# A change to a kernel

A Trainium2 kernel in raw Bass. Each change is traced through the code before it is run; then its result is given, and at the end why.

## The inputs

The reference program's inputs, by name, type and shape:

~~~text
x: float32 [128, 64, 768]
adj: bool [128, 64, 64]
L0_gnn_Wq: float32 [768, 768]
L0_gnn_bq: float32 [768]
L0_gnn_Wk: float32 [768, 768]
L0_gnn_bk: float32 [768]
L0_gnn_Wv: float32 [768, 768]
L0_gnn_bv: float32 [768]
L0_gnn_Wf: float32 [768, 768]
L0_gnn_bf: float32 [768]
L1_gnn_W: float32 [12, 768, 64]
L1_gnn_b: float32 [64]
L1_gnn_w_src: float32 [12, 64, 1]
L1_gnn_w_dst: float32 [12, 64, 1]
L1_gnn_H_w: float32 [768, 768]
L1_gnn_H_b: float32 [768]
~~~

## The kernel

This version passes the check below. Parts that the changes do not touch are left out, as marked.

~~~python
from contextlib import ExitStack
import concourse.bass as bass
import numpy as np
from concourse import mybir
F32 = mybir.dt.float32
F16 = mybir.dt.float16
BF16 = mybir.dt.bfloat16
U32 = mybir.dt.uint32
U8 = mybir.dt.uint8
ALU = mybir.AluOpType
ACT = mybir.ActivationFunctionType
AX_X = mybir.AxisListType.X
AX_XY = mybir.AxisListType.XY
MAX_OVER_PARTITIONS = bass.bass_isa.ReduceOp.max
P = 128
# ... lines 16 to 20 left out
DMA = 16
# ... lines 22 to 29 left out
WQ, WK, WV, WF, WL, WG = range(6)
BY_LARGEST = (WL,)
# ... lines 32 to 46 left out
def build_two_layer_gnn(nc, x, adj, wq, bq, wk, bk, wv, bv, wf, bf, wl, b1, w_src, w_dst, wg, bg, out):
    G, N, C = x.shape
    KT = C // P
# ... lines 50 to 54 left out
    assert 2 * N == P and KT == H0 and E1 == N
# ... lines 56 to 58 left out
    with ExitStack() as ctx:
        def sb(name, shape, dt=F32):
            return ctx.enter_context(nc.sbuf_tensor(name, shape, dt))
        def sem(name):
            return ctx.enter_context(nc.semaphore(name))
        pair_att = [ctx.enter_context(nc.psum_tensor(f"pair_att{t}", [P, 1024], F32)) for t in range(2)]
        pair_prj = [ctx.enter_context(nc.psum_tensor(f"pair_prj{t}", [P, 1024], F32)) for t in range(2)]
        w_hi = sb("w_hi", [P, 6, KT, C], F16)
        w_lo = sb("w_lo", [P, 6, KT, C], F16)
        bf_row = sb("bf_row", [P, C])
        h_hi = sb("h_hi", [P, T, C], F16)
        bv_col = sb("bv_col", [P, KT])
# ... lines 71 to 74 left out
        bq_col = sb("bq_col", [P, KT])
        bk_col = sb("bk_col", [P, KT])
# ... lines 77 to 90 left out
        to_true = sb("to_true", [P, 1])
# ... lines 92 to 97 left out
        w_undo = sb("w_undo", [P, 8])
# ... lines 99 to 116 left out
        arena = sb("arena", [P, 23 * C + 2 * N])
        def units(first, n):
            return arena[:, first * C:(first + n) * C]
        def tiles(first):
            return units(first, T).rearrange("p (t c) -> p t c", t=T)
        def split(first, shape, **k):
            v = units(first, 2).bitcast(F16)
# ... lines 124 to 127 left out
        ht1_hi, ht1_lo = split(9, "p (k n) -> p k n", k=KT)
# ... lines 129 to 131 left out
        ht0_hi, ht0_lo = split(17, "p (k n) -> p k n", k=KT)
        qt = units(19, 2).rearrange("p (k n) -> p k n", k=KT)
        ct_hi, ct_lo = split(19, "p (t k n) -> p t k n", t=T, k=KT)
        past_qt = 21 * C + N
        kt = arena[:, past_qt:past_qt + 2 * C].rearrange("p (k n) -> p k n", k=KT)
        p0_place = sb("p0_place", [P, C])
        p0 = p0_place[:].rearrange("p (h n) -> p h n", h=T * H0)
        p1_place = sb("p1_place", [P, T * C])
        p1 = p1_place[:].rearrange("p (t a n) -> p t a n", t=T, a=H1)
        vals_hi, vals_lo = [p1_place[:, n * C:(n + 1) * C].bitcast(F16).rearrange("p (t c) -> p t c", t=T)
                            for n in range(2)]
        def halves(place, first, **k):
            return [place[:, first + n * C:first + (n + 1) * C].bitcast(F16).rearrange("p (a n) -> p a n", **k)
                    for n in range(2)]
        pt0 = halves(arena, past_qt, a=T * H0)
        pt1 = [halves(arena, 7 * C, a=H1), halves(p1_place, 0, a=H1)]
        GAPS = H1 + 1
        SPREAD = (GAPS + H1) * N
        def spread(first):
            return [arena[:, first + n * SPREAD // 2:first + (n + 1) * SPREAD // 2].bitcast(F16) for n in range(2)]
        e0 = spread(19 * C)
        e1 = spread(past_qt)
        def blocks(e):
            return e[:, N:].rearrange("p (a z n) -> p a z n", a=H1, z=2)[:, :, 0, :]
        def gaps_in(flat):
            return flat.rearrange("p (s u n) -> p s u n", s=2, u=GAPS + H1)[:, :, 0:GAPS + H1:2, :]
        def gaps(first):
            return gaps_in(arena[:, first:first + SPREAD].bitcast(F16))
        h_lo = rows.rearrange("p t c -> p (t c)").bitcast(F16).rearrange("p (t s c) -> p t s c", t=T, s=2)[:, :, 0, :]
        h_hi_full = h_hi[:].rearrange("p t c -> p (t c)").bitcast(F32)
# ... lines 162 to 168 stand in the diff
        end_e1 = [end_flat[:, n * SPREAD:(n + 1) * SPREAD] for n in range(2)]
        end_pt1 = halves(arena, 17 * C, a=H1)
        end_gate = spent[1][:, 3 * C:5 * C].rearrange("p (t c) -> p t c", t=T)
        end_p = [[v.rearrange("p a n -> p (a n)")[:, 0:C].rearrange("p (a n) -> p a n", a=H1) for v in pt]
                 for pt in (pt1[0], end_pt1)]
        def is_end(g):
            return isinstance(g, int) and g >= GROUPS - 2
        def end_units(n, first):
            return [spent[n][:, u * C:(u + 1) * C] for u in range(first, first + 3)]
        def scratch(t, g):
            if is_end(g):
                return end_units(0, 3 * t) if g == GROUPS - 2 else end_units(1, 6 + 3 * t)
            return s1, s2, s3
        def tanh_scratch(t, g):
            if isinstance(g, int) and g == GROUPS - 1:
                return end_units(0, 6 + 3 * t)
            return s1, s2, s3
        def held(g):
# ... lines 187 to 193 left out
        def context_of(t, g):
            return pair_att[t][:, 512 * g:512 * g + H0 * N].rearrange("p (k n) -> p k n", k=KT)
        LANDED = 2 * T * DMA
        logit_rhs = [s.bitcast(BF16)[:, 0:C] for s in (s2, s3)]
        staging = [s.rearrange("p (k n) -> p k n", k=KT)
# ... lines 199 to 201 left out
        weight_loaded = [[sem(f"weight_loaded{m}_{half}") for half in range(2)] for m in range(6)]
# ... lines 203 to 211 left out
        weight_ready = sem("weight_ready")
# ... lines 213 to 228 left out
        first_lo = sem("first_lo")
# ... lines 230 to 250 left out
        q_psum = sem("q_psum")
        q_ready = sem("q_ready")
        k_psum = sem("k_psum")
        k_ready = sem("k_ready")
# ... lines 255 to 309 left out
        max1_ready = sem("max1_ready")
        shifted1 = sem("shifted1")
        exp1_ready = sem("exp1_ready")
        sum1_ready = sem("sum1_ready")
        rinv1_ready = sem("rinv1_ready")
        rinv1_scaled = sem("rinv1_scaled")
        o_psum = sem("o_psum")
        o_norm = sem("o_norm")
        o_biased = sem("o_biased")
        o_min = sem("o_min")
        h_again = sem("h_again")
        o_exp = sem("o_exp")
        elu_ready = sem("elu_ready")
        diff_ready = sem("diff_ready")
        gated = sem("gated")
        y_ready = sem("y_ready")
        block = ctx.enter_context(nc.Block())
        def columns(half):
# ... lines 328 to 334 stand in the diff
        def made_ready(m, half):
            return LOW_ORDER.index((m, half)) + 1
        def chunk(c):
            return slice(c * P, (c + 1) * P)
        def steps(eng, one):
            def flags(i):
                return [0 <= g < GROUPS for g in (i, i - 1, i - 2, i + 1)]
            for i in (0, 1):
                one(i, *flags(i))
            with eng.Fori(2, GROUPS - 1) as i:
                one(i, True, True, True, True)
            for i in range(GROUPS - 1, GROUPS + 2):
                one(i, *flags(i))
        @block.sync
        def _(sp):
            weights = [wq, wk, wv, wf, wl, wg]
            def load_weight(m):
                w = weights[m].rearrange("(k p) n -> p k n", p=P)
                for half in range(2):
                    sp.dma_start(staging[m][:, :, columns(half)], w[:, :, columns(half)])\
                        .then_inc(weight_loaded[m][half], DMA)
            sp.dma_start(rows[:, 0, :], x_g[0, :, 0, :]).then_inc(rows_early, DMA)
            sp.dma_start(rows[:, 1, :], x_g[0, :, 1, :]).then_inc(rows_loaded, DMA)
            load_weight(WQ)
            sp.dma_start(bv_row, bv.partition_broadcast(P)).then_inc(bv_loaded, DMA)
            for dst, src in ((bq_col, bq), (bk_col, bk)):
                sp.dma_start(dst[:], src).then_inc(columns_loaded, DMA)
            with nc.allow_non_contiguous_dma(reason="one column of 768 values"):
                sp.dma_start(bv_col[:], bv.rearrange("(k p) -> p k", p=P)).then_inc(bv_loaded, DMA)
            load_weight(WK)
            load_weight(WV)
            sp.dma_start(adj_u8[:], adj_g[0]).then_inc(adj_loaded, DMA)
            load_weight(WF)
            sp.dma_start(bf_row[:], bf.partition_broadcast(P)).then_inc(bf_loaded, DMA)
            sp.wait_ge(t_first, 2)
# ... lines 370 to 375 stand in the diff
            for dst, src in ((src_row, w_src), (dst_row, w_dst)):
                sp.dma_start(dst[:], src.rearrange("a e o -> (a e o)").partition_broadcast(P)).then_inc(const_loaded, DMA)
            sp.wait_ge(weight_ready, made_ready(WQ, 1))
            load_weight(WL)
            def transpose_rows(n, part, ht, g):
                after_held(sp, transposes_held, (hi_made, lo_made)[part][n], 2 * g + 2 if n else 2 * g)
                for t in range(T):
                    sp.dma_start_transpose(ht[:, :, t * P:(t + 1) * P], (h_hi, h_lo)[part][:, t, :])\
                        .then_inc(ht_landed[n], DMA)
            def transpose_blocks(pt, e, landed):
                for g in range(2):
                    r = slice(N * g, N * g + N)
                    sp.dma_start_transpose(pt[:, :, r], e[r, (1 - g) * N:(1 - g) * N + 2 * C]).then_inc(landed, DMA)
            def one(i, now, mid, last, nxt):
                j, p = i - 1, i - 2
                first = isinstance(i, int) and i == 0
                tail, final = mid and not now, last and not mid
                def first_probabilities(g, zeroed):
# ... lines 394 to 403 left out
                def store(g, t):
                    after_alone(sp, eye_made, y_ready, 2 * g + t + 1)
                    sp.dma_start(out_g[g, :, t, :], held(g)[:, t, :]).then_inc(out_stored, DMA)
# ... lines 407 to 416 left out
                def load_adjacency():
                    after_alone(sp, eye_made, not_adj_made, i)
                    sp.dma_start(adj_u8[:], adj_g[i]).then_inc(adj_loaded, DMA)
# ... lines 420 to 425 left out
                if mid:
                    if isinstance(j, int) and j == 0:
                        sp.wait_ge(weight_ready, made_ready(WG, 1))
# ... lines 429 to 437 left out
                if now and not first and not second:
                    load_adjacency()
                if nxt and not first:
                    after_alone(sp, eye_made, ht_landed[1], LANDED * (j + 1))
                    sp.dma_start(rows, x_g[i + 1]).then_inc(rows_loaded, DMA)
# ... lines 443 to 445 left out
                if now and mid:
                    after_alone(sp, eye_made, full_made[1], 2 * j + 2)
                    after_alone(sp, eye_made, kept, j + 1)
                    sp.dma_start(x1, x_g[i]).then_inc(x1_loaded, DMA)
                if now and not first:
# ... lines 451 to 456 left out
                    after_held(sp, transposes_held, v_psum, 2 * i + 2)
                    transpose_rows(0, 0, ht0_hi, i + 1)
                    transpose_rows(0, 1, ht0_lo, i + 1)
                if mid:
                    first_probabilities(j, j + 1)
            steps(sp, one)
            sp.wait_ge(out_stored, 2 * DMA * GROUPS)
        @block.tensor
        def _(pe):
            def weight(m, k, part):
                return (w_hi, w_lo)[part][:, m, k, :]
            WIDE_FIRST, NARROW_FIRST = ((0, 512), (512, C)), ((512, C), (0, 512))
            def project_rows(m, lhs, t, pair, done, between=None, pieces=WIDE_FIRST):
                for lo, hi in pieces:
                    for k in range(KT):
                        for n, (a, b) in enumerate(((0, 0), (0, 1), (1, 0))):
                            mm = nc.tensor.matmul(pair[:, lo:hi], lhs(a, k), weight(m, k, b)[:, lo:hi],
                                                  start=(k == 0 and n == 0), stop=(k == KT - 1 and n == 2))
# ... lines 475 to 486 stand in the diff
                for c in range(3):
                    o = (3 * half + c) * P
                    for k in range(KT):
                        for n, (a, b) in enumerate(((0, 0), (0, 1), (1, 0))):
                            mm = nc.tensor.matmul(pair[:, c * 256:(c + 1) * 256], weight(m, k, a)[:, o:o + P],
                                                  (ht0_hi, ht0_lo)[b][:, k, :],
                                                  start=(k == 0 and n == 0), stop=(k == KT - 1 and n == 2))
                mm.then_inc(done, 1)
            def transpose_rows(t, done):
                for k in range(KT):
                    mm = nc.tensor.transpose(pair_prj[t][:, k * P:(k + 1) * P], rows[:, t, k * P:(k + 1) * P], ident[:])
                mm.then_inc(done, 1)
            def attend1(t, g):
                for a in range(H1):
                    c = slice(a * E1, (a + 1) * E1)
                    pt1_hi, pt1_lo = pt1_of(t, g)
                    parts = ((pt1_hi, h1v_hi), (pt1_hi, h1v_lo), (pt1_lo, h1v_hi))
                    for n, (pt, hv) in enumerate(parts):
                        mm = nc.tensor.matmul(pair_att[t][:, c], pt[:, a, :], hv[:, t, c], start=(n == 0), stop=(n == 2))
                mm.then_inc(o_psum, 1)
            def bias_of_values():
                pe.wait_ge(bv_split, 2)
                pe.wait_ge(v_ready, 2)
                pe.wait_ge(weight_ready, made_ready(WF, 1))
                for lo, hi in ((0, 512), (512, C)):
                    for k in range(KT):
                        for n, (a, b) in enumerate(((0, 0), (0, 1), (1, 0))):
                            mm = nc.tensor.matmul(pair_prj[1][:, lo:hi], (bv_hi, bv_lo)[a][:, k, :],
                                                  weight(WF, k, b)[:, lo:hi],
                                                  start=(k == 0 and n == 0), stop=(k == KT - 1 and n == 2))
                mm.then_inc(bv_psum, 1)
# ... lines 518 to 521 left out
            def one(i, now, mid, last, nxt):
                j, p = i - 1, i - 2
                first = isinstance(i, int) and i == 0
                first_mid = isinstance(i, int) and i == 1
                tail, final = mid and not now, last and not mid
                def end_transpose(t):
                    pe.wait_ge(end_full, t + 1)
                    for k in range(KT):
                        mm = nc.tensor.transpose(pair_prj[t][:, k * P:(k + 1) * P], rows[:, t, k * P:(k + 1) * P],
                                                 ident[:])
                    mm.then_inc(end_turned, 1)
                def project_h(t, between=None):
                    if tail:
                        pe.wait_ge(end_lo, t + 1)
                    else:
                        pe.wait_ge(ht_landed[1], LANDED * (j + 1))
                    if now:
                        pe.wait_ge(v_ready, 2 * i + t + 1)
                    project_rows(WL, lambda a, k: (ht1_hi, ht1_lo)[a][:, k, t * P:(t + 1) * P], t,
                                 pair_prj[t], h_psum, between)
                def turn_probabilities():
                    pe.wait_ge(p0_ready, 1)
                    for a in range(T * H0):
                        for g in range(2):
                            r = slice(g * N, (g + 1) * N)
                            mm = nc.tensor.matmul(pair_att[0][r, a * N:(a + 1) * N], p0[r, a, :], ident[r, r], start=True,
                                                  stop=True)
# ... lines 549 to 554 stand in the diff
                                 pair_prj[t], v_psum, between, WIDE_FIRST if between is None else NARROW_FIRST)
                def attend(t):
                    if t == 0:
                        pe.wait_ge(h_ready, 2 * p + 2)
                    pe.wait_ge(pt1_hi_landed[t], GRAPHS * (p + 1))
                    pe.wait_ge(pt1_lo_landed[t], GRAPHS * (p + 1))
                    attend1(t, p)
                def scores():
                    pe.wait_ge(k_ready, 2 * i + 2)
                    for t in range(T):
                        if last:
                            pe.wait_ge(o_norm, 2 * p + t + 1)
                        else:
                            after(pe, ct_ready, 2 * i - 1 + t)
                        for h in range(H0):
                            for g in range(2):
                                nodes = slice(t * P + g * N, t * P + (g + 1) * N)
                                mm = nc.tensor.matmul(pair_att[t][g * N:(g + 1) * N, h * N:(h + 1) * N],
                                                      qt[:, h, nodes], kt[:, h, nodes], start=True, stop=True)
                        mm.then_inc(s_psum, 1)
                def context(t):
                    pe.wait_ge(v_ready, 2 * i + t + 1)
                    if first:
# ... lines 578 to 582 left out
                    for h in range(H0):
                        for n, (v, pt) in enumerate(parts0):
                            for g in range(2):
                                r = slice(g * N, (g + 1) * N)
                                mm = nc.tensor.matmul(pair_att[t][:, 512 * g + h * N:512 * g + (h + 1) * N],
                                                      v[r, t, h * P:(h + 1) * P], pt[r, t * H0 + h, r],
                                                      start=(n == 0), stop=(n == 2))
                    mm.then_inc(ct_psum, 1)
                def project_gate(t, between=None):
                    if first_mid:
                        pe.wait_ge(weight_ready, made_ready(WG, 1))
                    pe.wait_ge(h_ready, 2 * j + t + 1)
                    project_rows(WG, lambda a, k: (ht1_hi, ht1_lo)[a][:, k, t * P:(t + 1) * P], t,
                                 pair_prj[t], g_psum, between, WIDE_FIRST if between is None else NARROW_FIRST)
                def logit_operands():
# ... lines 598 to 601 left out
                    for t in range(T):
                        mm = nc.tensor.matmul(pair_prj[0][:, 512 + t * N:512 + (t + 1) * N],
                                              dst_terms[:, t, :], node_eye[:], start=True, stop=True)
                    mm.then_inc(rhs_psum, 1)
                    for t in range(T):
                        mm = nc.tensor.matmul(pair_prj[0][:, t * P:(t + 1) * P],
                                              parts_place[:, t * 2 * PARTS1:t * 2 * PARTS1 + P], ident_bf[:],
                                              start=True, stop=True)
                    mm.then_inc(lhs_psum, 1)
                def logits():
                    for t in range(T):
                        pe.wait_ge(logit_lhs_ready, j + 1)
                        pe.wait_ge(logit_rhs_ready, 2 * j + t + 1)
                        if now:
# ... lines 616 to 618 left out
                        for lo, hi in ((0, 512), (512, C)):
                            mm = nc.tensor.matmul(pair_att[t][:, lo:hi], logit_lhs[:, t, :],
                                                  logit_rhs[t][:, lo:hi], start=True, stop=True)
                        mm.then_inc(z_psum, 1)
# ... lines 623 to 629 left out
                def end_logits(t):
                    pe.wait_ge(logit_lhs_ready, j + t + 1)
                    pe.wait_ge(logit_rhs_ready, 2 * j + t + 1)
                    for lo, hi in ((0, 512), (512, C)):
                        mm = nc.tensor.matmul(pair_att[t][:, lo:hi], logit_lhs[:, t, :], logit_rhs[t][:, lo:hi],
                                              start=True, stop=True)
                    mm.then_inc(z_psum, 1)
                def end_turn(t):
                    pe.wait_ge(exp1_ready, 2 * j + t + 1)
                    for a in range(H1):
                        for g in range(2):
                            r = slice(g * N, (g + 1) * N)
                            mm = nc.tensor.matmul(pair_att[t][r, a * N:(a + 1) * N], p1[r, t, a, :], ident[r, r],
                                                  start=True, stop=True)
                    mm.then_inc(end_turned, 1)
                def end_attend(t):
# ... lines 646 to 648 left out
                    for a in range(H1):
                        c = slice(a * E1, (a + 1) * E1)
                        for n, (pt, hv) in enumerate(((hi, h1v_hi), (hi, h1v_lo), (lo, h1v_hi))):
                            for g in range(2):
                                r = slice(g * N, (g + 1) * N)
                                mm = nc.tensor.matmul(pair_att[t][r, c], pt[r, a, :], hv[r, t, c], start=(n == 0),
                                                      stop=(n == 2))
                    mm.then_inc(o_psum, 1)
                def project_output(t):
                    pe.wait_ge(ct_ready, 2 * i + t + 1)
                    if first and t == 1:
# ... lines 660 to 663 left out
                    elif mid:
# ... lines 665 to 667 left out
                    project_rows(WF, lambda a, k: (ct_hi, ct_lo)[a][:, t, k, :], t, pair_prj[t], f_psum)
                if tail:
                    end_transpose(0)
                    attend(0)
                    project_h(0, between=lambda: end_transpose(1))
                    attend(1)
                    project_h(1)
                    end_operands(0)
                    project_gate(0, between=lambda: end_logits(0))
                    end_operands(1)
                    project_gate(1, between=lambda: end_logits(1))
                    end_turn(0)
                    end_turn(1)
                    return
                if final:
                    end_attend(0)
                    end_attend(1)
                    return
# ... lines 686 to 693 stand in the diff
                        pe.wait_ge(ht_landed[0], LANDED * i)
                        after(pe, x1_ready, 2 * i - 1)
                        project_columns(WQ, 0, pair_prj[0], q_psum)
                        after(pe, x1_ready, 2 * i)
# ... lines 698 to 714 stand in the diff
                    scores()
                    project_v(0)
                    project_v(1, between=turn_probabilities)
                elif now:
                    project_v(0)
                    scores()
                    project_v(1)
                if mid:
                    if first_mid:
                        pe.wait_ge(weight_ready, made_ready(WL, 1))
                    project_h(0)
                    project_h(1)
                    project_gate(0)
                if now:
                    context(0)
                    context(1)
                if first:
                    bias_of_values()
# ... lines 733 to 735 left out
                if now:
# ... lines 737 to 740 left out
        def _(dve):
# ... lines 742 to 746 left out
            def col(tensor, n):
                return tensor[:, n:n + 1]
# ... lines 749 to 751 left out
            def largest(m, half):
                dve.wait_ge(weight_loaded[m][half], DMA)
                nc.vector.tensor_reduce(w_top[:, m, half:half + 1], staging[m][:, :, columns(half)], AX_XY, ALU.max,
                                        apply_absolute_value=True).then_inc(weight_top[m], 1)
            def scale_weight(m):
                dve.wait_ge(weight_all, m + 1)
                scale(nc.vector.tensor_tensor(col(w_pow, m), w_all[:, m, 0:1], w_all[:, m, 1:2],
                                              ALU.max if m in BY_LARGEST else ALU.add))
                power_of_two(col(w_pow, m), col(w_pow, m))
                scale(nc.vector.reciprocal(col(w_rec, m), col(w_pow, m)))
                nc.vector.tensor_scalar(col(w_scale, m), col(w_rec, m), W_TOP, None, ALU.mult).then_inc(weight_scaled, 1)
                undo = 1.0 / W_TOP if m == WF else 1.0 / (W_TOP * HN)
                scale(nc.vector.tensor_scalar(col(w_undo, m), col(w_pow, m), undo, None, ALU.mult))
                if m == WL:
                    scale(nc.vector.tensor_scalar(col(w_undo, 7), col(w_undo, WL), 1.0 / (HV * P_TOP), None, ALU.mult))
            def split_bias_of_values():
                dve.wait_ge(bv_loaded, 2 * DMA)
                scale(nc.vector.tensor_reduce(col(w_pow, 6), bv_row, AX_X, ALU.max, apply_absolute_value=True))
                power_of_two(col(w_pow, 6), col(w_pow, 6))
                scale(nc.vector.reciprocal(col(w_rec, 6), col(w_pow, 6)))
                scale(nc.vector.tensor_scalar(col(bv_scale, 0), col(w_rec, 6), B_TOP, None, ALU.mult))
                scale(nc.vector.tensor_scalar(col(bv_scale, 1), col(w_pow, 6), 1.0 / B_TOP, None, ALU.mult))
                across = bv_col[:].unsqueeze(2).broadcast_to([P, KT, P])
                nc.vector.tensor_scalar(bv_hi, across, col(bv_scale, 0), None, ALU.mult).then_inc(bv_split, 1)
                dve.wait_ge(bv_split, 1)
                nc.vector.scalar_tensor_tensor(bv_lo, across, col(bv_scale, 0), bv_hi, ALU.mult,
                                               ALU.subtract).then_inc(bv_split, 1)
            def undo_with_values():
                scale(nc.vector.tensor_tensor(col(w_undo, 6), col(w_undo, WF), col(bv_scale, 1), ALU.mult))
                scale(nc.vector.tensor_scalar(col(w_pow, 7), col(w_pow, WV), 1.0 / (VS * W_TOP * HN), None, ALU.mult))
                scale(nc.vector.tensor_tensor(col(w_undo, WF), col(w_undo, WF), col(w_pow, 7), ALU.mult))
            def low_weight(m, half):
                dve.wait_ge(weight_hi, made_high(m, half))
                nc.vector.scalar_tensor_tensor(w_lo[:, m, :, columns(half)], staging[m][:, :, columns(half)],
                                               col(w_scale, m), w_hi[:, m, :, columns(half)],
                                               ALU.mult, ALU.subtract).then_inc(weight_ready, 1)
# ... lines 788 to 824 left out
            def biased_columns(half, pair, dst, bias, undo, ready):
                nc.vector.scalar_tensor_tensor(
                    dst[:, 3 * half:3 * half + 3, :], pair[:, 0:C].rearrange("p (c n) -> p c n", c=3), undo,
                    bias[:, 3 * half:3 * half + 3].unsqueeze(2).broadcast_to([P, 3, 2 * P]),
                    ALU.mult, ALU.add).then_inc(ready, 1)
            def p1_low(t, g):
# ... lines 831 to 833 left out
                elif not is_end(g):
                    dve.wait_ge(pt1_lo_landed[0], GRAPHS * (g + 1))
                elif g == GROUPS - 1:
# ... lines 837 to 840 left out
            def sum_and_invert(t, g):
# ... lines 842 to 847 left out
                nc.vector.tensor_scalar(rinv1[:, t, :], rinv1[:, t, :], col(w_undo, 7), None, ALU.mult)\
# ... lines 849 to 902 left out
            dve.wait_ge(rows_early, DMA)
            first_variance(0)
            dve.wait_ge(rows_loaded, DMA)
# ... lines 906 to 908 left out
            largest(WQ, 1)
            split_bias_of_values()
            scale_weight(WQ)
            dve.wait_ge(first_hi, 1)
            nc.vector.tensor_tensor(ht0_lo, ht_first, ht0_hi, ALU.subtract).then_inc(first_lo, 1)
            largest(WK, 1)
            dve.wait_ge(columns_loaded, 2 * DMA)
            def one(i, now, mid, last, nxt):
                j, p = i - 1, i - 2
                first = isinstance(i, int) and i == 0
                tail, final = mid and not now, last and not mid
                def h_low(t):
                    dve.wait_ge(th_ready, 2 * j + t + 1)
                    nc.vector.scalar_tensor_tensor(h1v_lo[:, t, :], pair_prj[t][:, 0:C], HV, h1v_hi[:, t, :],
# ... lines 923 to 928 left out
                def low_values(t):
                    dve.wait_ge(v_hi_ready, 2 * i + t + 1)
                    nc.vector.scalar_tensor_tensor(vals_lo[:, t, :], pair_prj[t][:, 0:C], VS, vals_hi[:, t, :],
                                                   ALU.mult, ALU.subtract).then_inc(v_ready, 1)
                def scaled_scores():
                    dve.wait_ge(adj_loaded, DMA * (i + 1))
# ... lines 935 to 978 left out
                def h_low(t):
                    dve.wait_ge(h_hi_ready, 2 * j + t + 1)
                    nc.vector.scalar_tensor_tensor(h1v_lo[:, t, :], pair_prj[t][:, 0:C], HV, h1v_hi[:, t, :],
                                                   ALU.mult, ALU.subtract).then_inc(h_ready, 1)
                def context_low(t):
                    dve.wait_ge(ct_hi_ready, 2 * i + t + 1)
                    for g in range(2):
                        lo = nc.vector.scalar_tensor_tensor(ct_lo[:, t, :, g * N:(g + 1) * N], context_of(t, g), 1.0 / P_TOP,
                                                            ct_hi[:, t, :, g * N:(g + 1) * N], ALU.mult, ALU.subtract)
                    lo.then_inc(ct_ready, 1)
                def keep_x1(t):
                    dve.wait_ge(bf_added, 2 * i + t + 1)
                    dve.wait_ge(f_psum, 2 * i + t + 1)
                    nc.vector.scalar_tensor_tensor(x1[:, t, :], pair_prj[t][:, 0:C], col(w_undo, WF), x1[:, t, :],
                                                   ALU.mult, ALU.add).then_inc(x1_ready, 1)
                def gate_argument(t):
                    dve.wait_ge(g_psum, 2 * j + t + 1)
                    nc.vector.scalar_tensor_tensor(gate_of(j)[:, t, :], pair_prj[t][:, 0:C], col(w_undo, WG),
# ... lines 997 to 1011 left out
                def spread_over_heads(t):
                    dve.wait_ge(rhs_psum, j + 1)
                    nc.vector.tensor_tensor(
                        logit_rhs[t].rearrange("p (a n) -> p a n", a=H1),
                        pair_prj[0][:, 512 + t * N:512 + (t + 1) * N].unsqueeze(1).broadcast_to([P, H1, N]),
# ... lines 1017 to 1054 left out
                                              neg_l1[:].unsqueeze(2).broadcast_to([P, H1, N])).then_inc(masked1, 1)
                def end_probabilities_low(t):
                    dve.wait_ge(end_hi, T + t + 1)
                    hi, lo = end_p[t]
                    nc.vector.scalar_tensor_tensor(lo, heads1(pair_att[t][:, 0:C]), P_TOP, hi, ALU.mult, ALU.subtract)\
                        .then_inc(end_lo, 1)
                def shift1(t):
                    n = 2 * j + t + 1
                    dve.wait_ge(masked1, n)
                    nc.vector.tensor_reduce(max1[:, t, :], p1[:, t], AX_X, ALU.max).then_inc(max1_ready, 1)
                    dve.wait_ge(max1_ready, n)
                    nc.vector.tensor_tensor(p1[:, t], p1[:, t], max1[:, t, :].unsqueeze(2).broadcast_to([P, H1, N]),
                                            ALU.subtract).then_inc(shifted1, 1)
                def fold_bias():
                    dve.wait_ge(bf_loaded, DMA)
                    dve.wait_ge(bv_psum, 1)
                    nc.vector.scalar_tensor_tensor(bf_row[:], pair_prj[1][:, 0:C], col(w_undo, 6), bf_row[:],
                                                   ALU.mult, ALU.add).then_inc(bf_folded, 1)
                if first:
# ... lines 1074 to 1100 stand in the diff
                    dve.wait_ge(rows_loaded, 2 * DMA)
                    variance(0, rows, 1)
                    context_low(0)
                    context_low(1)
                    offset(0, 1)
                    fold_bias()
                    low_part(0, 0, 1)
                    low_part(0, 1, 2)
                    keep_x1(0)
                    largest(WL, 0)
                    largest(WL, 1)
                    keep_x1(1)
                    scale_weight(WL)
                    nc.vector.tensor_scalar(not_adj[:], adj_u8[:], -1.0, 1.0, ALU.mult, ALU.add)\
                        .then_inc(not_adj_made, 1)
                    scale_weight(WG)
                    return
                def end_variance(t):
# ... lines 1119 to 1132 left out
                def end_low(t):
                    dve.wait_ge(end_hi, t + 1)
                    nc.vector.tensor_tensor(ht1_lo[:, :, t * P:(t + 1) * P],
                                            pair_prj[t][:, 0:C].rearrange("p (k n) -> p k n", k=KT),
# ... lines 1137 to 1190 left out
                if now:
                    dve.wait_ge(q_psum, 2 * i + 1)
                    biased_columns(0, pair_prj[0], qt, bq_col, col(w_undo, WQ), q_ready)
                if isinstance(i, int) and i == 1:
                    low_weight(WL, 0)
# ... lines 1196 to 1200 left out
                if now:
                    dve.wait_ge(q_psum, 2 * i + 2)
                    biased_columns(1, pair_prj[1], qt, bq_col, col(w_undo, WQ), q_ready)
                if isinstance(i, int) and i == 1:
                    low_weight(WL, 1)
# ... lines 1206 to 1208 left out
                if now:
                    dve.wait_ge(k_psum, 2 * i + 1)
# ... lines 1211 to 1213 left out
                    biased_columns(0, pair_prj[0], kt, bk_col, col(w_undo, WK), k_ready)
                if isinstance(i, int) and i == 1:
                    low_weight(WG, 0)
# ... lines 1217 to 1219 left out
                if now:
                    dve.wait_ge(k_psum, 2 * i + 2)
                    biased_columns(1, pair_prj[1], kt, bk_col, col(w_undo, WK), k_ready)
                if isinstance(i, int) and i == 1:
                    low_weight(WG, 1)
# ... lines 1225 to 1227 left out
                if nxt and not second:
                    dve.wait_ge(rows_loaded, DMA * (i + 2))
# ... lines 1230 to 1234 left out
                if now:
# ... lines 1236 to 1241 left out
                if second:
                    dve.wait_ge(rows_loaded, DMA * (i + 2))
# ... lines 1244 to 1259 left out
                if now:
# ... lines 1261 to 1263 left out
                if now:
# ... lines 1265 to 1281 left out
                elif now:
# ... lines 1283 to 1289 left out
                if now:
# ... lines 1291 to 1295 left out
        def _(act):
            def magnitudes(m, half):
                act.wait_ge(weight_loaded[m][half], DMA)
                nc.scalar.activation(w_hi[:, m, :, columns(half)], staging[m][:, :, columns(half)], ACT.Abs,
                                     accum_out=w_top[:, m, half:half + 1]).then_inc(weight_top[m], 1)
            def high_weight(m, half):
                act.wait_ge(weight_scaled, m + 1)
                nc.scalar.activation(w_hi[:, m, :, columns(half)], staging[m][:, :, columns(half)], ACT.Copy,
                                     scale=w_scale[:, m:m + 1]).then_inc(weight_hi, 1)
# ... lines 1305 to 1312 left out
            def p1_high(t, g):
# ... lines 1314 to 1317 left out
                elif t == 1:
# ... lines 1319 to 1343 left out
            for t in range(T):
                act.wait_ge(t_first, t + 1)
                nc.scalar.activation(ht_first[:, :, t * P:(t + 1) * P],
                                     pair_prj[t][:, 0:C].rearrange("p (k n) -> p k n", k=KT), ACT.Copy)\
                    .then_inc(first_whole, 1)
            magnitudes(WQ, 0)
            act.wait_ge(first_whole, 2)
            nc.scalar.activation(ht0_hi, ht_first, ACT.Copy).then_inc(first_hi, 1)
            magnitudes(WK, 0)
            high_weight(WQ, 0)
            high_weight(WQ, 1)
            high_weight(WK, 0)
            magnitudes(WV, 0)
            high_weight(WK, 1)
            for half in range(2):
                magnitudes(WF, half)
            for half in range(2):
                high_weight(WV, half)
            def one(i, now, mid, last, nxt):
                j, p = i - 1, i - 2
                first = isinstance(i, int) and i == 0
                tail, final = mid and not now, last and not mid
                def high_values(t):
                    act.wait_ge(v_psum, 2 * i + t + 1)
                    nc.scalar.activation(vals_hi[:, t, :], pair_prj[t][:, 0:C], ACT.Copy, scale=VS)\
                        .then_inc(v_hi_ready, 1)
                def h_tanh(t):
# ... lines 1371 to 1373 left out
                    elif t == 0:
# ... lines 1375 to 1377 left out
                    nc.scalar.activation(tanh_scratch(t, j)[0], pair_prj[t][:, 0:C], ACT.Tanh, scale=w_undo[:, WL:WL + 1])\
                        .then_inc(th_ready, 1)
                def h_high(t):
                    if tail:
                        act.wait_ge(o_psum, 2 * p + t + 1)
                    nc.scalar.activation(h1v_hi[:, t, :], pair_prj[t][:, 0:C], ACT.Copy, scale=HV)\
# ... lines 1384 to 1397 left out
                def logit_left():
                    act.wait_ge(lhs_psum, j + 1)
                    nc.scalar.activation(logit_lhs[0:PARTS1].rearrange("p t n -> p (t n)"),
                                         pair_prj[0][0:PARTS1, 0:T * P], ACT.Copy).then_inc(logit_lhs_ready, 1)
# ... lines 1402 to 1413 left out
                def end_high(t):
                    act.wait_ge(end_turned, t + 1)
                    nc.scalar.activation(ht1_hi[:, :, t * P:(t + 1) * P],
                                         pair_prj[t][:, 0:C].rearrange("p (k n) -> p k n", k=KT), ACT.Copy)\
# ... lines 1418 to 1449 left out
                    output_exp(1, p)
                    return
                if last:
                    p1_high(1, p)
                if mid:
                    act.wait_ge(shift_ready[1], j + 1)
                    act.wait_ge(ht_landed[0], LANDED * i)
                    normalise(1, x1)
                if last:
                    output_parts(0, p)
                    output_parts(1, p)
                if now and not first:
                    high_values(0)
                second = isinstance(i, int) and i == 1
                def normalise_next():
                    act.wait_ge(shift_ready[0], i + 2)
                    act.wait_ge(ht_landed[1], LANDED * (j + 1))
                    normalise(0, rows)
# ... lines 1468 to 1477 stand in the diff
                        r = slice(g * N, (g + 1) * N)
                        nc.scalar.activation(pt0[0][r, :, r],
                                             pair_att[0][r, 0:C].rearrange("p (a n) -> p a n", n=N), ACT.Copy, scale=P_TOP)\
                            .then_inc(pt0_hi_made, 1)
                    high_values(1)
                elif now:
                    act.wait_ge(s_psum, 2 * i + 2)
                    nc.scalar.activation(gaps(19 * C), zero[:].unsqueeze(2).unsqueeze(3).broadcast_to([P, 2, GAPS, N]),
                                         ACT.Copy).then_inc(p0_gaps, 1)
                    act.wait_ge(shifted0, i + 1)
                    nc.scalar.activation(p0, p0, ACT.Exp).then_inc(exp0_ready, 1)
                    high_values(1)
                    act.wait_ge(p0_ready, i + 1)
                    nc.scalar.activation(blocks(e0[0]), p0, ACT.Copy, scale=P_TOP).then_inc(p0_hi_made, 1)
                if second:
                    act.wait_ge(weight_ready, made_ready(WG, 1))
                if mid:
                    h_parts(0)
# ... lines 1496 to 1499 left out
                if now:
                    context_high(0)
                    context_high(1)
                if first:
                    act.wait_ge(shift_ready[0], 2)
                    normalise(0, rows)
                    act.wait_ge(weight_ready, made_ready(WF, 1))
                    for half in range(2):
                        magnitudes(WG, half)
                if mid:
# ... lines 1510 to 1516 left out
                    if now and not nxt:
# ... lines 1518 to 1520 left out
                if first:
                    for m in (WL, WG):
                        for half in range(2):
                            high_weight(m, half)
            steps(act, one)
        @block.gpsimd
        def _(pool):
# ... lines 1528 to 1535 left out
            nc.gpsimd.memset(to_true[:], 1.0 / HN).then_inc(const_made, 1)
# ... lines 1537 to 1555 left out
            for m in (WQ, WK, WV, WF):
# ... lines 1557 to 1559 left out
            pool.wait_ge(const_loaded, 4 * DMA)
            def one(i, now, mid, last, nxt):
                j, p = i - 1, i - 2
                first = isinstance(i, int) and i == 0
                tail, final = mid and not now, last and not mid
# ... lines 1565 to 1577 left out
                def keep_scales():
                    pool.wait_ge(h_again, 2 * p + 2)
                    pool.wait_ge(tile_shift, T + 1)
                    both = to_true[:].broadcast_to([P, T])
                    nc.gpsimd.tensor_tensor(keep_rstd[:], rstd[1][:], both, ALU.mult)
                    nc.gpsimd.tensor_tensor(keep_shift[:], shift[1][:], both, ALU.mult).then_inc(kept, 1)
                def keep_copy():
                    after(pool, out_stored, 2 * DMA * j)
                    after(pool, full_made[1], 2 * j + 2)
                    both = to_true[:].broadcast_to([P, T])
# ... lines 1588 to 1590 left out
                def products(t):
# ... lines 1592 to 1595 left out
                    elif not tail:
# ... lines 1597 to 1633 left out
                if second:
                    pool.wait_ge(weight_ready, made_ready(WG, 1))
# ... lines 1636 to 1640 left out
                if nxt and not first:
# ... lines 1642 to 1654 left out
                if now:
                    pool.wait_ge(x1_loaded, DMA * (i + 1))
                    if first:
# ... lines 1658 to 1660 left out
                if now and not nxt:
                    end_power(0)
                if first:
                    top_weight(WL)
                    top_weight(WG)
# ... lines 1666 to 1684 left out
~~~

## The check

Each version is built for the chip and then run in the instruction-level simulator with its race detector on. The run must end, and the outputs must be finite and agree with the reference within bounds. A version can fail by a data race, a semaphore race, a deadlock, NaN or inf, wrong values, a read of memory that it has not written, or a refusal by the build. The simulator fills memory that was never written with NaN and refuses most reads of bytes that still belong to an earlier tile.

## Change 1, to the kernel above

~~~diff
--- before.py
+++ after.py
@@ -162,7 +162,7 @@
         bv_row = h_hi_full
         bv_hi, bv_lo = [units(12, 1).bitcast(F16)[:, n * C:(n + 1) * C].rearrange("p (k n) -> p k n", k=KT)
                         for n in range(2)]
-        ht_first = kt
+        ht_first = p1_place[:].rearrange("p (k n) -> p k n", k=KT)
         late_hi, late_lo = [w[:, WL:WG + 1].rearrange("p m k n -> p (m k n)").bitcast(F32) for w in (w_hi, w_lo)]
         spent = [w[:, WQ:WF + 1].rearrange("p m k n -> p (m k n)").bitcast(F32) for w in (w_hi, w_lo)]
         end_flat = w_lo[:, WQ].rearrange("p k n -> p (k n)")[:, 0:2 * SPREAD]
@@ -328,7 +328,7 @@
             return slice(half * (C // 2), (half + 1) * (C // 2))
         GRAPHS = 2 * DMA
         HIGH_ORDER = [(m, half) for m in (WQ, WK, WV, WF, WL, WG) for half in range(2)]
-        LOW_ORDER = [(WK, 0), (WK, 1), (WQ, 0), (WV, 0), (WV, 1), (WF, 0), (WF, 1), (WQ, 1), (WL, 0), (WL, 1), (WG, 0),
+        LOW_ORDER = [(WK, 0), (WK, 1), (WV, 0), (WV, 1), (WQ, 0), (WF, 0), (WF, 1), (WQ, 1), (WL, 0), (WL, 1), (WG, 0),
                      (WG, 1)]
         def made_high(m, half):
             return HIGH_ORDER.index((m, half)) + 1
@@ -370,6 +370,7 @@
             sp.dma_start(rows, x_g[1]).then_inc(rows_loaded, DMA)
             sp.dma_start(x1, x_g[0]).then_inc(x1_loaded, DMA)
             sp.wait_ge(weight_ready, made_ready(WK, 1))
+            sp.wait_ge(k_psum, 2)
             load_weight(WG)
             for dst, src in ((bg_row[:], bg), (b1_row[:], b1)):
                 sp.dma_start(dst, src.partition_broadcast(P)).then_inc(const_loaded, DMA)
@@ -475,12 +476,12 @@
                     if between is not None and (lo, hi) == pieces[0]:
                         between()
                 mm.then_inc(done, 1)
-            def first_columns(half, pair, done):
-                pe.wait_ge(weight_loaded[WQ][half], DMA)
+            def first_columns(m, half, pair, done):
+                pe.wait_ge(weight_loaded[m][half], DMA)
                 for c in range(3):
                     o = (3 * half + c) * P
                     for k in range(KT):
-                        mm = nc.tensor.matmul(pair[:, c * 256:(c + 1) * 256], staging[WQ][:, k, o:o + P],
+                        mm = nc.tensor.matmul(pair[:, c * 256:(c + 1) * 256], staging[m][:, k, o:o + P],
                                               ht_first[:, k, :], start=(k == 0), stop=(k == KT - 1))
                 mm.then_inc(done, 1)
             def project_columns(m, half, pair, done):
@@ -549,6 +550,7 @@
                     mm.then_inc(p0_turned, 1)
                 def project_v(t, between=None):
                     if first:
+                        pe.wait_ge(first_lo, 1)
                         pe.wait_ge(weight_ready, made_ready(WV, 1))
                     pe.wait_ge(k_ready, 2 * i + t + 1)
                     project_rows(WV, lambda a, k: (ht0_hi, ht0_lo)[a][:, k, t * P:(t + 1) * P], t,
@@ -686,8 +688,8 @@
                 if now:
                     if first:
                         pe.wait_ge(first_whole, 2)
-                        first_columns(0, pair_prj[0], q_psum)
-                        first_columns(1, pair_prj[1], q_psum)
+                        first_columns(WQ, 0, pair_prj[0], q_psum)
+                        first_columns(WQ, 1, pair_prj[1], q_psum)
                     else:
                         if first_mid:
                             pe.wait_ge(weight_ready, made_ready(WQ, 1))
@@ -698,17 +700,18 @@
                         project_columns(WQ, 1, pair_prj[1], q_psum)
                 if last:
                     attend(0)
-                if now:
-                    if first:
-                        pe.wait_ge(first_lo, 1)
-                        pe.wait_ge(weight_ready, made_ready(WK, 0))
+                if first:
+                    pe.wait_ge(q_ready, 1)
+                    first_columns(WK, 0, pair_prj[0], k_psum)
+                elif now:
                     pe.wait_ge(q_ready, 2 * i + 1)
                     project_columns(WK, 0, pair_prj[0], k_psum)
                 if last:
                     attend(1)
-                if now:
-                    if first:
-                        pe.wait_ge(weight_ready, made_ready(WK, 1))
+                if first:
+                    pe.wait_ge(q_ready, 2)
+                    first_columns(WK, 1, pair_prj[1], k_psum)
+                elif now:
                     pe.wait_ge(q_ready, 2 * i + 2)
                     project_columns(WK, 1, pair_prj[1], k_psum)
                 if first:
@@ -1074,27 +1077,27 @@
                     dve.wait_ge(q_psum, 1)
                     biased_columns(0, pair_prj[0], qt, bq_col, col(to_true, 0), q_ready)
                     scale_weight(WK)
-                    low_weight(WK, 0)
                     largest(WV, 1)
-                    low_weight(WK, 1)
                     dve.wait_ge(q_psum, 2)
                     biased_columns(1, pair_prj[1], qt, bq_col, col(to_true, 0), q_ready)
+                    low_weight(WK, 0)
+                    scale_weight(WV)
+                    low_weight(WK, 1)
                     dve.wait_ge(k_psum, 1)
-                    biased_columns(0, pair_prj[0], kt, bk_col, col(w_undo, WK), k_ready)
-                    scale_weight(WV)
+                    biased_columns(0, pair_prj[0], kt, bk_col, col(to_true, 0), k_ready)
+                    low_weight(WV, 0)
+                    low_weight(WV, 1)
+                    scale_weight(WF)
                     low_weight(WQ, 0)
-                    low_weight(WV, 0)
                     dve.wait_ge(k_psum, 2)
-                    biased_columns(1, pair_prj[1], kt, bk_col, col(w_undo, WK), k_ready)
-                    low_weight(WV, 1)
+                    biased_columns(1, pair_prj[1], kt, bk_col, col(to_true, 0), k_ready)
                     scaled_scores()
                     shift0()
-                    scale_weight(WF)
+                    low_weight(WF, 0)
                     normal0()
-                    low_weight(WF, 0)
+                    low_weight(WF, 1)
                     low_values(0)
                     turned_low()
-                    low_weight(WF, 1)
                     low_values(1)
                     undo_with_values()
                     low_weight(WQ, 1)
@@ -1468,10 +1471,10 @@
                 if nxt and not first and not second:
                     normalise_next()
                 if first:
+                    high_weight(WF, 0)
+                    high_weight(WF, 1)
                     act.wait_ge(shifted0, 1)
                     nc.scalar.activation(p0, p0, ACT.Exp).then_inc(exp0_ready, 1)
-                    high_weight(WF, 0)
-                    high_weight(WF, 1)
                     high_values(0)
                     act.wait_ge(p0_turned, 1)
                     for g in range(2):
~~~

### Trace

1. The diff in order.
 - `ht_first` moves from `kt` (arena, from `past_qt`) to `p1_place`.
 - `LOW_ORDER` puts (WV,0),(WV,1) before (WQ,0).
 - SP adds `sp.wait_ge(k_psum, 2)` before `load_weight(WG)`.
 - `first_columns` takes `m`.
 - `project_v` gains a wait on `first_lo` when `first`.
 - In step 0, PE computes K from raw `staging[WK]` into `pair_prj[0]` and `pair_prj[1]`, and drops the waits on WK's halves.
 - DVE reorders its first block and undoes K with `col(to_true, 0)`.
 - ACT makes WF's high halves before the first `Exp`.

2. Size and shape of `ht_first`. `p1_place` is [P, T*C] with T*C = 2*768 = 1536 fp32. The view needs KT*2P = 6*256 = 1536. It fills the place exactly and keeps the shape that `kt` had, with fp32 operands for the same matmul form as WQ.

3. Does anything else touch `p1_place` while `ht_first` lives? `vals_hi`, `vals_lo`, `p1` and `pt1[1]` share it. ACT writes `ht_first` after `t_first`; its readers are ACT (`first_hi`), DVE (`first_lo`) and PE (WQ, WK columns). The first later printed writer is `high_values(0)`, which waits for `v_psum >= 1`. PE raises that in `project_v(0)`, after both WK calls in program order, and matmuls complete in order by the Trainium skill's page "TensorE: Matmul & The Clock Gate". The DVE read is covered because `project_v` now waits `first_lo >= 1`, and DVE itself waited `first_hi` first. `vals_lo` follows through `v_hi_ready`. The writer is behind all three readers. Left-out helpers such as `first_variance` could use the place as scratch, but `ht_first` holds transposes of rows already scaled by HN (the undo is `1.0 / HN`), so the variance comes before them.

4. Who writes `kt` now? `biased_columns(0, pair_prj[0], kt, ...)` after `k_psum >= 1`, while PE may be running `first_columns(WK, 1)`. With the old alias this would overwrite an operand; with the move PE reads `p1_place` and `staging[WK]` only, so there is no overlap.

5. Lifetime of `staging[WK]`. PE now reads it until `k_psum` = 2. DVE's `low_weight(WK, 1)` raises `weight_ready` to 2, possibly before PE finishes, and SP's WG load follows. If WG lands on WK's place (the list is left out), the old wait alone would race. The new wait for `k_psum` at 2 needs both WK calls finished. WL loads after `weight_ready` 8, later in the same SP queue. That closes the reuse.

6. PSUM use. PE waits `q_ready` 1 before K into `pair_prj[0]` and 2 before `pair_prj[1]`. `project_v(0)` waits `k_ready` 1 and `project_v(1)` waits 2. Column chunks are 256 fp32 at 0, 256 and 512: chunks 0 and 1 share a bank, each group is closed before the next opens, so `start` clears only the bits of a finished group.

7. Values of K. `ht_first` is HN times h, the raw weight has no scale, and `to_true` is `1.0 / HN`, the same factor as Q's first step. `to_true` is already read by DVE for Q, before K on the same queue. The product is right, in fp32.

8. Counts on `weight_ready`. The DVE emits WK0, WK1, WV0, WV1, WQ0, WF0, WF1, WQ1. The new list gives 1, 2, 3, 4, 5, 6, 7, 8 in that order. `made_ready(WV,1)` becomes 4, and WF,1 stays 7 and WQ,1 stays 8. In step 1 PE waits for 8 before WQ, so the dropped WK waits (1 and 2) are covered before `project_columns(WK, ...)`. The `weight_scaled` order remains WQ, WK, WV, WF, matching `m + 1`.

9. Does the reordered DVE block form a cycle with ACT? ACT runs high WQ0, WQ1, WK0 (scaled 2), magnitudes WV0, high WK1, magnitudes WF0 and WF1, high WV0 and WV1 (scaled 3), high WF0 and WF1 (scaled 4), then `shifted0`.
 - DVE `low_weight(WK,0)` needs `weight_hi` 3, which needs only scaled 2, already given.
 - `scale_weight(WV)` needs `weight_all` 3, from `largest(WV,1)` (earlier) and magnitudes WV0, which needs no later DVE work.
 - `low_weight(WV,0)` needs `weight_hi` 5, from scaled 3, already given, and WF's load, which SP issues without a wait.
 - `scale_weight(WF)` needs `weight_all` 4, from ACT's two WF magnitudes, which precede high WV.
 - `low_weight(WQ,0)` needs 1, long met.
 - ACT's high WF waits scaled 4, issued by DVE before `shift0`, so `shifted0` follows without a loop. `low_weight(WF,0)` needs `weight_hi` 7, made before the `Exp` wait; `normal0` then gets `exp0_ready`; `low_weight(WF,1)` needs 8, also already made.
 No cycle appears.

10. PE, SP and Pool. PE needs `q_ready` 1, then 2, then `k_ready` 2 for `scores`, then WV ready 4 for `project_v(0)`; DVE gives 4 before waiting for `k_psum` 2, and `turn_probabilities` waits `p0_ready` from `normal0`, which depends on `s_psum` only. `low_values(0)` comes after and needs `project_v(0)`. SP's new wait delays `const_loaded`, and with it the Pool loop; of Pool's work `k_psum` 2 needs only some that stands before that wait, so this closes too. Several PE increments feed `k_psum`, all from one engine in order.

11. ACT's high WF before `Exp` writes `w_hi[WF]`, whose only earlier printed use is the magnitudes' output on the same engine. `bias_of_values` on PE waits `made_ready(WF,1)` = 7. `magnitudes(WG)` waits for the same 7, and PE's reads of `staging[WK]` were over before `v_psum`, which ACT had already waited for.

12. Weighing. The riskiest new access is PE reading raw `staging[WK]` and `ht_first` in `p1_place` until K is done; `sp.wait_ge(k_psum, 2)` closes the first and `pe.wait_ge(first_lo, 1)` with `v_psum` closes the second. What remains is the left-out staging list and early scratch. The forecast is a pass.

Verdict before the run: it passes the check (chance of passing: 86 in 100).

### Result

The version passed the check. It also gave the right result on a Trainium2 chip.

## Why change 1 passed

A near version failed with a data race:

~~~text
RaceCondition: Single-core race (core 0)
WRITE(arena) without proper synchronization with prior op READ(arena) which is PE instruction #49, but this WRITE is only synchronized with PE instructions through #48. The current op is SDMA packets on HWDGE queue of SP (qSPDynamicHW) engines 0,1,2,3,4,5,6,7,8,9,10,11,12,13,14,15 (#18 on engine 0).
Prior Instruction I-354 :  PE Matmult wait:S[weight_loaded1_0]>=16 out=[dt.float32@pair_prj0_set:[[1024, 128], [1, 256]]] in=[dt.float32@p1_place_set:[[1536, 128], [1, 256]], dt.float32@arena_set+4608:[[17792, 128], [1, 128]]] start_tensor_calc=True stop_tensor_calc=False tile_size=(128, 128) tile_position=(0, 0) 
[cut]
~~~

From that version to this one:

~~~diff
--- before.py
+++ after.py
@@ -371,4 +371,5 @@
             sp.dma_start(x1, x_g[0]).then_inc(x1_loaded, DMA)
             sp.wait_ge(weight_ready, made_ready(WK, 1))
+            sp.wait_ge(k_psum, 2)
             load_weight(WG)
             for dst, src in ((bg_row[:], bg), (b1_row[:], b1)):
~~~

The risk is the new reader of `staging[WK]`. Before the change, PE made K through `project_columns(WK, ...)` from `w_hi` and `w_lo`, so raw WK was read only by ACT and DVE, for its magnitudes and for the split. `weight_ready` at `made_ready(WK, 1)` = 2 was therefore enough before `load_weight(WG)`. Now `first_columns(WK, ...)` makes PE read `staging[m]` itself, and DVE's `low_weight(WK, 1)` says nothing about those matmuls. `sp.wait_ge(k_psum, 2)` does: PE raises `k_psum` on the last matmul of each half, and the Trainium skill's page on TensorE says matmuls complete in program order.

The near version lacks only that line. Its message names a PE matmul waiting on `weight_loaded1_0` (WK, half 0), with `p1_place` as moving operand and `arena_set+4608` as the other. The later write is an SP-queue DMA into `arena`, ordered only through PE #48 while the read is #49. The staging list is not printed, so WG's load is the likely writer, as the one load directly behind the added wait.

The deciding rule comes from the code and the message: a DMA that reuses a buffer must be ordered after every reader. The other hazard, DVE writing `kt` during the second WK call, is avoided by moving `ht_first` to `p1_place`.

The trace in hindsight. The forecast was right. Step 5 decided it: it named PE's read of `staging[WK]`, the insufficiency of `weight_ready` at 2, and the added wait. Step 10 is false where it says `normal0` "depends on `s_psum` only". It also needs `exp0_ready`, and `scaled_scores()` waits for `adj_loaded`. Neither makes a cycle, so the finding stands. Steps 4 and 5 rested on the left-out staging list; the near run settles that a DMA from SP's queue reuses arena bytes that the WK matmul reads. The pass settles step 3's doubt about early scratch in `p1_place` and bears out step 9's finding of no cycle, as far as the simulator checks.

To carry over. When a matmul is switched from a converted copy to the raw staging buffer, check that the DMA which later refills that buffer waits for the matmul's completion as well as for the conversion.
